# A change to a kernel

A Trainium2 kernel in Tile for eight cores. Each change is traced through the code before it is run; then its result is given, and at the end why.

## The inputs

From the reference program:

~~~python
kernel_name = 'mk_adj_preln_d1_adj_r2_a94aad'
_drawn_inputs = setup_float32
def setup_float32(seed: int=0):
    np.random.seed(seed)
    _w = jnp.asarray
    def _rec_inputs():
        import jax
        import jax.numpy as jnp
        _gk = jax.random.key(0)
        x = 7.22e-05 + 1 * jax.random.normal(jax.random.fold_in(_gk, 1), (8, 1024, 512), jnp.float32)
        _a = jax.random.bernoulli(jax.random.fold_in(_gk, 2), 0.015625, (8, 1024, 1024))
        _a = jnp.logical_or(_a, jnp.swapaxes(_a, -1, -2))
        _a = jnp.logical_or(_a, jnp.eye(1024, dtype=bool))
        _af = _a.astype(jnp.float32)
        _af = _af * jax.random.uniform(jax.random.fold_in(_gk, 3), (8, 1024, 1024), jnp.float32, 0.05, 4.42607)
        adj = _af
        return (x, adj)
    x, adj = _rec_inputs()
    def _L0_gnn_setup():
        import jax, jax.numpy as jnp
        import numpy as np
        NUM_HEADS = 16
        key = jax.random.key(0)
        ks = jax.random.split(key, 7)
        B, N, D = (16, 256, 512)
        return {'x': jax.random.normal(ks[0], (B, N, D), dtype=jnp.float32), 'spatial_encoding': jax.random.normal(ks[1], (B, N, N), dtype=jnp.float32), 'edge_encoding': jax.random.normal(ks[2], (B, N, N), dtype=jnp.float32), 'Wq': jax.random.normal(ks[3], (D, D), dtype=jnp.float32) * D ** (-0.5), 'Wk': jax.random.normal(ks[4], (D, D), dtype=jnp.float32) * D ** (-0.5), 'Wv': jax.random.normal(ks[5], (D, D), dtype=jnp.float32) * D ** (-0.5), 'Wo': jax.random.normal(ks[6], (D, D), dtype=jnp.float32) * D ** (-0.5)}
    _L0_gnn_all = _L0_gnn_setup()
    _L0_gnn_in = {k: v for k, v in _L0_gnn_all.items() if k in ('Wq', 'Wk', 'Wv', 'Wo')}
    del _L0_gnn_all
    return {'x': x, 'adj': adj, 'L0_gnn_Wq': _L0_gnn_in['Wq'], 'L0_gnn_Wk': _L0_gnn_in['Wk'], 'L0_gnn_Wv': _L0_gnn_in['Wv'], 'L0_gnn_Wo': _L0_gnn_in['Wo']}
def setup_float32(seed=0):
    import zlib
    import numpy as np
    out = dict(_drawn_inputs(seed))
    spreads = {}
    factors = {'L0_gnn_Wq': 3.331, 'L0_gnn_Wk': 3.282}
    for name, (base, spread) in spreads.items():
        noise = np.random.default_rng([zlib.crc32(name.encode()), seed]).standard_normal(out[name].shape)
        drawn = base * np.exp(spread * noise) if base else spread * noise
        out[name] = jnp.asarray(drawn.astype(out[name].dtype))
    for name, factor in factors.items():
        out[name] = (out[name] * factor).astype(out[name].dtype)
    return out
def setup_inputs():
    return {k: jnp.asarray(v).astype(jnp.bfloat16) for k, v in setup_float32(0).items()}
~~~

## The kernel

This version passes the check below.

~~~python
from concourse import mybir
import concourse.bass as bass
import concourse.masks as masks
BF = mybir.dt.bfloat16
F32 = mybir.dt.float32
ACTF = mybir.ActivationFunctionType
ALU = mybir.AluOpType
ET_ = mybir.EngineType
N, D, H, HD = 1024, 512, 16, 32
NT = N // 128
KT = D // 128
HG = 4
CH = 256
NCH = N // CH
SCALE = D ** -0.5
EPS = 1e-5
LAG = 5
FIRST_AV = 7
TAIL = 12
SLACK, URGENT = 0.35, 1.2
ADJ_AT = (16, 20, 24, 28, 32, 36, 40, 44)
ADJ_MAX, REC_MIN, REC_MAX = 16.0, 1e-30, 1e13
OPEN_AT = 44
def input_shard_spec():
    ax = ("core_a", "core_b", "hbm")
    return {"x": (ax, None, None), "adj": (ax, None, None)}
def kernel(tc, ins, outs):
    nc = tc.nc
    x, adj = ins["x"], ins["adj"]
    out = outs[0]
    with (
        tc.sbuf_pool(name="const", bufs=1) as cp,
        tc.psum_pool(name="ps_s", bufs=2) as ps_s,
        tc.psum_pool(name="ps_a", bufs=1) as ps_a,
        tc.psum_pool(name="ps_m", bufs=1) as ps_m,
    ):
        xs = cp.tile([128, NT, D], BF, name="xs")
        xr = x[0].rearrange("(t p) d -> p t d", p=128)
        wall = cp.tile([128, 4, KT, D], BF, name="wall")
        wraw = {nm: wall[:, i] for i, nm in enumerate(("Wk", "Wq", "Wv", "Wo"))}
        wr = {nm: ins["L0_gnn_" + nm][:, :].rearrange("(t p) d -> p t d", p=128) for nm in wraw}
        adjs = cp.tile([128, NT, N], BF, name="adjs")
        ar = adj[0].rearrange("(t p) m -> p t m", p=128)
        for i in range(2):
            nc.sync.dma_start(out=xs[:, 2 * i:2 * i + 2, :], in_=xr[:, 2 * i:2 * i + 2, :])
        for nm in ("Wk", "Wq"):
            nc.sync.dma_start(out=wraw[nm][:, 0, :], in_=wr[nm][:, 0, :])
        nc.sync.dma_start(out=xs[:, 4:8, :], in_=xr[:, 4:8, :])
        nc.sync.dma_start(out=wraw["Wv"], in_=wr["Wv"])
        nc.sync.dma_start(out=adjs[:, 0:2, :], in_=ar[:, 0:2, :])
        nc.sync.dma_start(out=adjs[:, 2:4, :], in_=ar[:, 2:4, :])
        for nm in ("Wk", "Wq"):
            nc.sync.dma_start(out=wraw[nm][:, 1:4, :], in_=wr[nm][:, 1:4, :])
        for c in (2, 3):
            nc.sync.dma_start(out=adjs[:, 2 * c:2 * c + 2, :], in_=ar[:, 2 * c:2 * c + 2, :])
        nc.sync.dma_start(out=wraw["Wo"], in_=wr["Wo"])
        warm = cp.tile([128, 512], BF, name="warm")
        nc.gpsimd.memset(warm[:], 0.0)
        ident = cp.tile([128, 128], BF, name="ident")
        masks.make_identity(nc, ident[:])
        Vx = [[cp.tile([128, 4, 4, HD + 1], BF, name=f"V{g}{q}") for q in range(2)] for g in range(HG)]
        for g in range(HG):
            for q in range(2):
                nc.gpsimd.memset(Vx[g][q][:, :, :, HD:HD + 1], 1.0)
        hT = [[cp.tile([128, 2, 512], BF, name=f"hT{h}{k}") for k in range(2)] for h in range(2)]
        hn = [cp.tile([128, D], BF, name=f"hn{t}") for t in range(NT)]
        wkq = [cp.tile([128, 2, KT, 128], BF, name=f"wkq{g}") for g in range(HG)]
        wT = {nm: cp.tile([128, KT, D], BF, name="T" + nm) for nm in ("Wv", "Wo")}
        qT = [cp.tile([128, N], BF, name=f"qT{g}") for g in range(HG)]
        kT = [cp.tile([128, N], BF, name=f"kT{g}") for g in range(HG)]
        ET = [cp.tile([128, NT, CH], BF, name=f"ET{c}") for c in range(NCH)]
        recs = cp.tile([128, NT, H], F32, name="recs")
        good = cp.tile([128, NT * H + NT], BF, name="good")
        ones = cp.tile([128, 16], BF, name="ones")
        nc.gpsimd.memset(ones[:], 1.0)
        flag_all = cp.tile([1, 8, 16], F32, name="flag_all")
        flag_i = cp.tile([1, 1], mybir.dt.int32, name="flag_i")
        with (
            tc.sbuf_pool(name="work", bufs=2) as wp,
            tc.sbuf_pool(name="pp", bufs=9) as pp,
            tc.manual_schedule(engines={ET_.PE, ET_.Activation, ET_.DVE, ET_.Pool, ET_.SP}),
        ):
            def dummy(n, pool=None, name="misc"):
                p = (pool or ps_m).tile([128, 512], F32, name=name)
                for i in range(n):
                    nc.tensor.matmul(p[:], warm[:, 0:128], warm[:], start=True, stop=True, skip_group_check=True)
            sts = [cp.tile([128, 4, 6], F32, name=f"st{hf}") for hf in range(2)]
            def bn(t):
                nc.vector.bn_stats(sts[t // 4][:, t % 4, :], xs[:, t, :])
            def ln_stats(hf):
                ts = range(hf * 4, hf * 4 + 4)
                st = sts[hf]
                mv = wp.tile([128, 4, 2], F32, name="mv")
                for j, t in enumerate(ts):
                    nc.vector.bn_aggr(mv[:, j, :], st[:, j, :])
                ve = wp.tile([128, 4], F32, name="ve")
                nc.vector.tensor_scalar(ve[:], mv[:, :, 1], EPS, None, op0=ALU.add)
                sd = wp.tile([128, 4], F32, name="sd")
                nc.scalar.activation(sd[:], ve[:], ACTF.Sqrt)
                rs = wp.tile([128, 4], F32, name="rs")
                nc.vector.reciprocal(rs[:], sd[:])
                return mv, rs
            def ln_norm(hf, mv, rs, on_act, on_pool):
                nb = wp.tile([128, 4], F32, name="nb")
                nc.vector.scalar_tensor_tensor(nb[:], mv[:, :, 0], -1.0, rs[:], op0=ALU.mult, op1=ALU.mult)
                for j in range(4):
                    t = hf * 4 + j
                    if j in on_act:
                        nc.scalar.activation(hn[t][:], xs[:, t, :], ACTF.Identity, bias=nb[:, j:j + 1],
                                             scale=rs[:, j:j + 1])
                    else:
                        eng = nc.gpsimd if j in on_pool else nc.vector
                        eng.tensor_scalar(hn[t][:], xs[:, t, :], rs[:, j:j + 1], nb[:, j:j + 1],
                                          op0=ALU.mult, op1=ALU.add)
            def trans_h(hf, evac1):
                ps = [ps_m.tile([128, 2, 512], BF, name="misc"), ps_a.tile([128, 2, 512], BF, name="po")]
                for j in range(4):
                    for kt in range(KT):
                        nc.tensor.transpose(ps[kt // 2][:, kt % 2, j * 128:(j + 1) * 128],
                                            hn[hf * 4 + j][:, kt * 128:(kt + 1) * 128], ident[:])
                nc.vector.tensor_scalar(hT[hf][0][:], ps[0][:], 0.0, None, op0=ALU.max)
                evac1(hT[hf][1][:], ps[1][:])
            def relu_act(o, i):
                nc.scalar.activation(o, i, ACTF.Relu)
            def relu_dve(o, i):
                nc.vector.tensor_scalar(o, i, 0.0, None, op0=ALU.max)
            bank = {"pool": (ps_m, "misc")}
            done = {(0, 0, 0), (1, 0, 0)}
            def bank_tile(shape, dt):
                pool, name = bank["pool"]
                return pool.tile(shape, dt, name=name)
            def job_kq(g, copy=nc.vector.tensor_copy):
                p = {}
                def step(i):
                    if i == 0:
                        p[0] = bank_tile([128, 2, KT, 128], BF)
                    nm = ("Wk", "Wq")[i]
                    for kt in range(KT):
                        nc.tensor.transpose(p[0][:, i, kt, :], wraw[nm][:, g, kt * 128:(kt + 1) * 128], ident[:])
                    if i == 1:
                        copy(wkq[g][:], p[0][:])
                return [lambda i=i: step(i) for i in range(2)]
            def job_trans(nm, kh, copy=nc.vector.tensor_copy):
                p = {}
                def step(k2):
                    if k2 == 0:
                        p[0] = bank_tile([128, 2, 512], BF)
                    kt = kh * 2 + k2
                    for ot in range(KT):
                        nc.tensor.transpose(p[0][:, k2, ot * 128:(ot + 1) * 128],
                                            wraw[nm][:, ot, kt * 128:(kt + 1) * 128], ident[:])
                    if k2 == 1:
                        copy(wT[nm][:, kh * 2:kh * 2 + 2, :], p[0][:])
                        done.add((nm, kh))
                return [lambda i=i: step(i) for i in range(2)]
            def job_proj(which, g, hf):
                p = {}
                dst = (kT, qT)[which]
                def step(kt):
                    if kt == 0:
                        p[0] = bank_tile([128, 512], F32)
                    nc.tensor.matmul(p[0][:], wkq[g][:, which, kt, :], hT[hf][kt // 2][:, kt % 2, :],
                                     start=kt == 0, stop=kt == KT - 1)
                    if kt == KT - 1:
                        nc.vector.tensor_copy(dst[g][:, hf * 512:(hf + 1) * 512], p[0][:])
                        done.add((which, g, hf))
                return [lambda i=i: step(i) for i in range(KT)]
            def job_v(g, q):
                p = {}
                def step(j):
                    if j == 0:
                        p[0] = bank_tile([128, 4, 4, HD], F32)
                    for kt in range(KT):
                        nc.tensor.matmul(p[0][:, j], hT[q][kt // 2][:, kt % 2, j * 128:(j + 1) * 128],
                                         wT["Wv"][:, kt, g * 128:(g + 1) * 128],
                                         start=j == 0 and kt == 0, stop=j == 3 and kt == KT - 1,
                                         skip_group_check=True)
                    if j == 3:
                        nc.vector.tensor_copy(Vx[g][q][:, :, :, 0:HD], p[0][:])
                        done.add(("v", g, q))
                return [lambda i=i: step(i) for i in range(4)]
            def make_E(c):
                p = ps_s.tile([128, NT, CH], BF, name="s")
                for mt in range(NT):
                    for j in range(2):
                        nc.tensor.transpose(p[:, mt, j * 128:(j + 1) * 128],
                                            adjs[:, 2 * c + j, mt * 128:(mt + 1) * 128], ident[:])
                nc.scalar.activation(ET[c][:], p[:], ACTF.Exp, scale=2.0)
            def run(job):
                for s in job:
                    s()
            bank["pool"] = (ps_s, "s")
            dummy(8)
            for t in range(4):
                bn(t)
            mv0, rs0 = ln_stats(0)
            run(job_kq(0, copy=nc.scalar.copy))
            ln_norm(0, mv0, rs0, (2,), (3,))
            bn(4)
            bn(5)
            dummy(3, ps_s, "s")
            trans_h(0, relu_act)
            run(job_trans("Wv", 0, nc.scalar.copy))
            bn(6)
            bn(7)
            pk = ps_m.tile([128, 512], F32, name="misc")
            pq = ps_a.tile([128, 512], F32, name="po")
            for w, p in ((0, pk), (1, pq)):
                for kt in range(KT):
                    nc.tensor.matmul(p[:], wkq[0][:, w, kt, :], hT[0][kt // 2][:, kt % 2, :],
                                     start=kt == 0, stop=kt == KT - 1)
            mv1, rs1 = ln_stats(1)
            nc.scalar.copy(qT[0][:, 0:512], pq[:])
            nc.vector.tensor_copy(kT[0][:, 0:512], pk[:])
            ln_norm(1, mv1, rs1, (), (3,))
            BLK = [(0, 256), (256, 256), (512, 256), (768, 256), (768, 128), (896, 128)]
            phases = ([(c, 0) for c in (0, 1, 2, 3)]
                      + [(0, 1), (1, 1), (0, 2), (1, 2), (0, 3), (2, 1), (1, 3), (2, 2), (2, 3)]
                      + [(c, g) for c in (4, 5) for g in range(1, HG)])
            tiles = [(c, g, tp, h) for c, g in phases for tp in range(NT * BLK[c][1] // 512) for h in range(4)]
            units = [tiles[i:i + 3] for i in range(0, len(tiles), 3)]
            NU = len(units)
            fill = [[2, job_proj(0, 0, 1)], [5, job_trans("Wv", 1)], [6, job_v(0, 0)], [8, job_v(0, 1)],
                    [10, job_proj(1, 0, 1)]]
            for g, d in ((1, 20), (2, 31), (3, 41)):
                fill += [[d, job_kq(g)], [d, job_proj(0, g, 0)], [d, job_proj(1, g, 0)], [d, job_proj(0, g, 1)],
                         [d + 4, job_v(g, 0)], [d + 5, job_v(g, 1)]]
            fill += [[47, job_proj(1, 1, 1)], [48, job_trans("Wo", 0)], [48, job_trans("Wo", 1)]]
            fill += [[57, job_proj(1, 2, 1)], [63, job_proj(1, 3, 1)]]
            E_AT = {1: 0, 5: 1, 10: 2, 15: 3}
            state = {"P": {}, "po": None, "oT": {}, "lag": 0.0, "nav": 0}
            def geom(c, tp):
                n0, w = BLK[c]
                nk = 512 // w
                return n0, w, [tp * nk + k for k in range(nk)]
            def do_S(u):
                needed = {k for c, g, tp, h in units[u] for m in geom(c, tp)[2]
                          for k in ((0, g, m // 4), (1, g, BLK[c][0] // 512))}
                while not needed <= done:
                    one_step(u, True)
                ps = ps_s.tile([128, 3, 512], F32, name="s")
                n = len(units[u])
                for k in range(4):
                    for j, (c, g, tp, h) in enumerate(units[u]):
                        n0, w, mts = geom(c, tp)
                        if k >= len(mts):
                            continue
                        mt = mts[k]
                        nc.tensor.matmul(ps[:, j, k * w:(k + 1) * w],
                                         kT[g][h * 32:(h + 1) * 32, mt * 128:(mt + 1) * 128],
                                         qT[g][h * 32:(h + 1) * 32, n0:n0 + w],
                                         start=k == 0, stop=k == len(mts) - 1, skip_group_check=True)
                P = pp.tile([128, 3, 512], BF, name="P")
                nc.scalar.activation(P[:, 0:n], ps[:, 0:n], ACTF.Exp, scale=SCALE)
                state["P"][u] = P
            def do_mult(u):
                P = state["P"][u]
                eng = nc.gpsimd if (u % 4 == 3 and u < NU - TAIL) else nc.vector
                j = 0
                while j < len(units[u]):
                    c, g, tp, h = units[u][j]
                    e = j
                    while e < len(units[u]) and units[u][e][:3] == (c, g, tp):
                        e += 1
                    n0, w, mts = geom(c, tp)
                    eb = ET[n0 // CH][:, mts[0]:mts[-1] + 1, n0 % CH:n0 % CH + w]
                    Pv = P[:, j:e].rearrange("p j (k n) -> p j k n", n=w)
                    if e - j > 1:
                        eng.tensor_tensor(Pv, Pv, eb.unsqueeze(1).to_broadcast([128, e - j, len(mts), w]),
                                          op=ALU.mult)
                    else:
                        eng.tensor_tensor(Pv[:, 0], Pv[:, 0], eb, op=ALU.mult)
                    j = e
            av = [(u, j) for u in range(NU) for j in range(len(units[u]))]
            def do_AV(it):
                left = 4
                state["nav"] = 0
                while av and left and max(av[0][0] + (LAG if av[0][0] < NU - TAIL else 2), FIRST_AV) <= it:
                    u, j = av[0]
                    c, g, tp, h = units[u][j]
                    n0, w, mts = geom(c, tp)
                    if not {("v", g, m // 4) for m in mts} <= done:
                        break
                    av.pop(0)
                    left -= 1
                    state["nav"] += 1
                    P = state["P"][u]
                    if tp == 0 and h == 0:
                        state["po"] = ps_a.tile([128, w // 128, 4, HD + 1], F32, name="po")
                    po = state["po"]
                    for k, mt in enumerate(mts):
                        for nt in range(w // 128):
                            nc.tensor.matmul(po[:, nt, h, :], P[:, j, k * w + nt * 128:k * w + nt * 128 + 128],
                                             Vx[g][mt // 4][:, mt % 4, h, :],
                                             start=(mt == 0 and h == 0 and nt == 0),
                                             stop=(mt == NT - 1 and h == 3 and nt == w // 128 - 1),
                                             skip_group_check=True)
                    if mts[-1] == NT - 1 and h == 3:
                        end_phase(c, g)
                        break
            def end_phase(c, g):
                print("DBG end", c, g, state["it"], "fill", len(fill), [(j[0], len(j[1])) for j in fill[:6]])
                po = state["po"]
                ntn = BLK[c][1] // 128
                t0 = BLK[c][0] // 128
                rec = recs[:, t0:t0 + ntn, g * 4:g * 4 + 4]
                nc.vector.reciprocal(rec, po[:, :, :, HD])
                on = wp.tile([128, ntn, 4, HD], BF, name=f"on{ntn}")
                nc.vector.tensor_tensor(on[:], po[:, :, :, 0:HD],
                                        rec.unsqueeze(3).to_broadcast([128, ntn, 4, HD]), op=ALU.mult)
                add_job(1, 1, [lambda: phase_T(c, g, on)])
            later = []
            def add_job(wait, slack, job):
                later.append((state["it"] + wait, [state["it"] + wait + slack, job]))
            def release(it, force=False):
                for item in list(later):
                    if item[0] <= it or force:
                        later.remove(item)
                        at = 1 if fill and len(fill[0]) == 3 else 0
                        while at < len(fill) and fill[at][0] <= item[1][0]:
                            at += 1
                        fill.insert(at, item[1])
            oTt = [cp.tile([128, HG, 128], BF, name=f"oT{t}") for t in range(NT)]
            def phase_T(c, g, on):
                n0, w = BLK[c]
                ntn = w // 128
                p = bank_tile([128, ntn, 128], BF)
                for nt in range(ntn):
                    nc.tensor.transpose(p[:, nt, :], on[:, nt].rearrange("p h d -> p (h d)"), ident[:])
                for nt in range(ntn):
                    nc.vector.tensor_copy(oTt[n0 // 128 + nt][:, g, :], p[:, nt, :])
                done.add((c, g))
                if g == HG - 1 and c < len(BLK) - 1:
                    y = wp.tile([128, ntn, D], BF, name=f"y{ntn}")
                    for nt in range(ntn):
                        add_job(1, 2 + nt, job_out(c, nt, ntn, y))
            def job_out(c, nt, ntn, y):
                p = {}
                t = BLK[c][0] // 128 + nt
                def step(g):
                    if g == 0:
                        p[0] = bank_tile([128, 512], F32)
                    nc.tensor.matmul(p[0][:], oTt[t][:, g, :], wT["Wo"][:, g, :], start=g == 0, stop=g == HG - 1)
                    if g == HG - 1:
                        nc.vector.tensor_tensor(y[:, nt, :], p[0][:], xs[:, t, :], op=ALU.add)
                        if nt == ntn - 1:
                            sends.append((state["it"] + 1, c, y))
                return [lambda i=i: step(i) for i in range(HG)]
            def last_out(gs):
                t = NT - 1
                if gs[0] == 0:
                    state["fin"] = ps_s.tile([128, 512], F32, name="s")
                    nc.tensor.matmul(state["fin"][:], ident[:], xs[:, t, :], start=True, stop=False)
                for g in gs:
                    nc.tensor.matmul(state["fin"][:], oTt[t][:, g, :], wT["Wo"][:, g, :], start=False,
                                     stop=g == HG - 1)
                if gs[-1] == HG - 1:
                    y = wp.tile([128, 1, D], BF, name="y1")
                    nc.scalar.copy(y[:, 0, :], state["fin"][:])
                    exchange(len(BLK) - 1, y)
            sends = []
            land2 = cp.tile([128, 8, 2, D], BF, name="land2")
            adjv = adjs[:].rearrange("p t (h d) -> p t h d", h=2)
            wallv = wall[:].rearrange("p w (a t) d -> p (w a) t d", t=2)
            wallo = wall[:].rearrange("p w (a t) d -> p (w a) t d", t=1)
            slots_of = {0: adjv, 1: wallv, 2: land2[:], 4: wallo[:, 0:8], 5: wallo[:, 8:16]}
            outs_of = {0: adjs[:], 1: wall[:], 2: land2[:], 4: wall[:, 0:2], 5: wall[:, 2:4]}
            sem_of = {0: 0, 1: 1, 2: 2, 4: 0, 5: 1}
            state["cc"] = None
            def adj_step(i):
                u16 = mybir.dt.uint16
                f = land2[:].rearrange("p r t d -> p (r t d)").rearrange("p (t m) -> p t m", t=NT)
                if i < 4:
                    b = f[:, 2 * i:2 * i + 2, :]
                    nc.vector.tensor_scalar(b.bitcast(u16), adjs[:, 2 * i:2 * i + 2, :].bitcast(u16), 0x7FFF, None,
                                            op0=ALU.bitwise_and)
                    nc.vector.tensor_tensor(b[:, :, 0:512], b[:, :, 0:512], b[:, :, 512:1024], op=ALU.max)
                elif i < 6:
                    b = f[:, 4 * (i - 4):4 * (i - 4) + 4, :]
                    nc.vector.tensor_tensor(b[:, :, 0:256], b[:, :, 0:256], b[:, :, 256:512], op=ALU.max)
                elif i == 6:
                    for w in (128, 64):
                        nc.vector.tensor_tensor(f[:, :, 0:w], f[:, :, 0:w], f[:, :, w:2 * w], op=ALU.max)
                else:
                    am = wp.tile([128, NT], F32, name="am")
                    nc.vector.tensor_reduce(am[:], f[:, :, 0:64], axis=mybir.AxisListType.X, op=ALU.max)
                    le = wp.tile([128, NT], F32, name="le")
                    nc.vector.tensor_scalar(le[:], am[:], ADJ_MAX, None, op0=ALU.is_le)
                    nc.vector.scalar_tensor_tensor(good[:, NT * H:], am[:], 0.0, le[:], op0=ALU.is_gt, op1=ALU.mult)
            def flag():
                rf = recs[:].rearrange("p t h -> p (t h)")
                le = wp.tile([128, NT * H], F32, name="rle")
                nc.vector.tensor_scalar(le[:], rf, REC_MAX, None, op0=ALU.is_le)
                nc.vector.scalar_tensor_tensor(good[:, 0:NT * H], rf, REC_MIN, le[:], op0=ALU.is_ge, op1=ALU.mult)
                gm = wp.tile([128, 1], BF, name="gm")
                nc.vector.tensor_reduce(gm[:], good[:], axis=mybir.AxisListType.X, op=ALU.min)
                p = ps_m.tile([1, 16], F32, name="misc")
                nc.tensor.matmul(p[:], gm[:], ones[:], start=True, stop=True)
                mine = wp.tile([1, 16], F32, name="flag")
                nc.vector.tensor_scalar(mine[:], p[:], 127.5, None, op0=ALU.is_lt)
                cc = state["h"]
                inc = cc.remote_dma_broadcast_einops(flag_all[:], mine[:], remote_sem=cc.sems[2],
                                                     repeat="R p f -> S p R f")
                cc.wait_inc(cc.sems[2], inc, acquire=[flag_all[:]])
                nc.vector.tensor_reduce(flag_i[:], flag_all[:, :, 0], axis=mybir.AxisListType.X, op=ALU.max)
            def open_cc(blocks):
                if state["cc"]:
                    state["cc"].__exit__(None, None, None)
                state["cc"] = tc.collective(replica_groups=[list(range(8))],
                                            shared_outs=[outs_of[c] for c in blocks] + [flag_all[:]] * (len(blocks) == 2),
                                            sems=3)
                state["h"] = state["cc"].__enter__()
            def exchange(c, y):
                print("DBG exch", c, state["it"], NU)
                n0, w = BLK[c]
                cc = state["h"]
                recv = cc.sems[sem_of[c]]
                slots = slots_of[c]
                inc = cc.remote_dma_broadcast_einops(slots, y[:], remote_sem=recv, repeat="R p t d -> S p R t d")
                cc.wait_inc(recv, inc, acquire=[outs_of[c]])
                for r in range(8):
                    nc.sync.dma_start(out=out[r, n0:n0 + w].rearrange("(t p) d -> p t d", p=128), in_=slots[:, r])
                if c == 2:
                    open_cc((4, 5))
            banks = [(ps_m, "misc"), (ps_a, "po")]
            ended = {"misc": -1, "po": -1}
            def pick_bank(it):
                for b in banks[:2 if it < FIRST_AV - 1 else 1]:
                    if ended[b[1]] < it:
                        return b
                return None
            def one_step(it, force=False):
                job = fill[0]
                if len(job) == 2:
                    b = pick_bank(it) or (banks[0] if force else None)
                    if b is None:
                        return False
                    bank["pool"] = b
                    job.append(b[1])
                s = job[1].pop(0)
                if not job[1]:
                    fill.pop(0)
                    ended[job[2]] = it
                s()
                return True
            def run_fill(it):
                budget = 1.33 + (1.76 if it in E_AT else 0.0)
                used = state["lag"] + 0.38 + 0.2 * state["nav"] + (0.9 if it in E_AT else 0.0)
                while fill and used + 0.22 <= budget + (SLACK if fill[0][0] > it + 2 else URGENT if it < NU - 8 else 9):
                    if not one_step(it):
                        break
                    used += 0.22
                state["lag"] = max(0.0, used - budget)
            it = 0
            while it < NU or av or fill or later:
                state["it"] = it
                if it < NU:
                    do_S(it)
                if it == 1:
                    trans_h(1, relu_dve)
                if it in E_AT:
                    make_E(E_AT[it])
                do_AV(it)
                if it >= NU and "fin" not in state and (len(BLK) - 1, 1) in done:
                    last_out([0, 1])
                if it >= OPEN_AT and not state["cc"] and {("Wo", 0), ("Wo", 1)} <= done:
                    open_cc((0, 1, 2))
                if 0 < it <= NU:
                    release(it)
                    run_fill(it)
                elif it:
                    release(it, True)
                    while fill:
                        one_step(it, True)
                        release(it, True)
                for item in list(sends):
                    if item[0] <= it or it >= NU:
                        sends.remove(item)
                        exchange(*item[1:])
                if 0 < it <= NU:
                    do_mult(it - 1)
                if it in ADJ_AT:
                    adj_step(ADJ_AT.index(it))
                it += 1
            last_out([2, 3] if 'fin' in state else [0, 1, 2, 3])
            flag()
            state["cc"].__exit__(None, None, None)
        fl = nc.values_load(flag_i[0:1, 0:1], min_val=0, max_val=1)
        with tc.If(fl != 0):
            exact(tc, x, ar, out, xs, qT, kT, Vx, wT["Wo"], ident, adjs, ps_s, ps_a, ps_m)
def exact(tc, x, ar, out, xs, qT, kT, Vx, woT, ident, land, ps_s, ps_a, ps_m):
    nc = tc.nc
    AX = mybir.AxisListType.X
    with tc.sbuf_pool(name="slow", bufs=2) as sp, tc.sbuf_pool(name="slow1", bufs=1) as sp1:
        y = sp1.tile([128, NT, D], BF, name="y")
        for t in range(NT):
            a2 = sp.tile([128, N], BF, name="a2")
            nc.sync.dma_start(out=a2[:], in_=ar[:, t, :])
            nc.vector.tensor_scalar(a2[:], a2[:], 2.0, None, op0=ALU.mult)
            on = sp.tile([128, H, HD], BF, name="on")
            for h in range(H):
                g, r = h // 4, (h % 4) * 32
                s = ps_s.tile([128, 2, 512], F32, name="s")
                for j in range(2):
                    nc.tensor.matmul(s[:, j], qT[g][r:r + 32, t * 128:(t + 1) * 128],
                                     kT[g][r:r + 32, j * 512:(j + 1) * 512], start=True, stop=True)
                a = sp.tile([128, N], F32, name="a")
                nc.vector.scalar_tensor_tensor(a[:], s[:].rearrange("p j n -> p (j n)"), SCALE, a2[:],
                                               op0=ALU.mult, op1=ALU.add)
                st = sp.tile([128, 6], F32, name="st")
                nc.vector.tensor_reduce(st[:, 0:1], a[:], axis=AX, op=ALU.max)
                nc.vector.tensor_reduce(st[:, 1:2], a[:], axis=AX, op=ALU.min)
                nc.vector.scalar_tensor_tensor(st[:, 2:3], st[:, 1:2], -1.0, st[:, 0:1], op0=ALU.mult, op1=ALU.max)
                nc.vector.tensor_scalar(st[:, 3:4], st[:, 0:1], -1.0, None, op0=ALU.mult)
                P = sp.tile([128, N], BF, name="P")
                nc.scalar.activation(P[:], a[:], ACTF.Exp, bias=st[:, 3:4], accum_out=st[:, 4:5])
                nc.vector.reciprocal(st[:, 5:6], st[:, 4:5])
                nc.vector.scalar_tensor_tensor(st[:, 5:6], st[:, 2:3], 0.0, st[:, 5:6], op0=ALU.is_gt, op1=ALU.mult)
                pt = ps_m.tile([128, NT, 128], BF, name="misc")
                for mt in range(NT):
                    nc.tensor.transpose(pt[:, mt, :], P[:, mt * 128:(mt + 1) * 128], ident[:])
                PT = sp.tile([128, NT, 128], BF, name="PT")
                nc.vector.tensor_copy(PT[:], pt[:])
                o = ps_a.tile([128, HD], F32, name="po")
                for mt in range(NT):
                    nc.tensor.matmul(o[:], PT[:, mt, :], Vx[h // 4][mt // 4][:, mt % 4, h % 4, 0:HD], start=mt == 0, stop=mt == NT - 1)
                nc.vector.tensor_scalar(on[:, h, :], o[:], st[:, 5:6], None, op0=ALU.mult)
            ot = ps_m.tile([128, HG, 128], BF, name="misc")
            for g in range(HG):
                nc.tensor.transpose(ot[:, g, :], on[:, 4 * g:4 * g + 4, :].rearrange("p h d -> p (h d)"), ident[:])
            oT = sp.tile([128, HG, 128], BF, name="oT")
            nc.vector.tensor_copy(oT[:], ot[:])
            w = ps_a.tile([128, D], F32, name="po")
            for g in range(HG):
                nc.tensor.matmul(w[:], oT[:, g, :], woT[:, g, :], start=g == 0, stop=g == HG - 1)
            nc.vector.tensor_tensor(y[:, t, :], w[:], xs[:, t, :], op=ALU.add)
        slots = land[:].rearrange("p t (h d) -> p t h d", h=2)
        for c in range(NCH):
            with tc.collective(replica_groups=[list(range(8))], shared_outs=[land[:]], sems=1) as cc:
                inc = cc.remote_dma_broadcast_einops(slots, y[:, 2 * c:2 * c + 2, :], remote_sem=cc.sems[0],
                                                     repeat="R p t d -> S p R t d")
                cc.wait_inc(cc.sems[0], inc, acquire=[land[:]])
            for r in range(8):
                nc.sync.dma_start(out=out[r, c * CH:(c + 1) * CH].rearrange("(t p) d -> p t d", p=128),
                                  in_=slots[:, r])
~~~

## The check

Each version is built for the chip and then run in the instruction-level simulator with its race detector on. The run must end, and the outputs must be finite and agree with the reference within bounds. A version can fail by a data race, a semaphore race, a deadlock, NaN or inf, wrong values, a read of memory that it has not written, or a refusal by the build. The simulator fills memory that was never written with NaN and refuses most reads of bytes that still belong to an earlier tile. Tile gives a tile its slot at its first write; tiles of one tag take their slots in the order in which the code first writes them, while other ready work may be reordered; a deadlock over slots is found when the kernel is built. The race detector takes semaphore waits and drains, with what follows from them, as order. Queue order serves between TensorE's matmuls and transposes, except in the row-tile case below; on another engine it does not order a compute instruction's write after an earlier compute instruction's read, whatever the distance. It also counts as data races, when nothing orders them, two engines on one PSUM bank and 32-partition quadrant, reads included; two matmuls from different row tiles of one tiling mode into one bank and quadrant; and two Pool instructions in which different Q7 cores both read or both write the same 16 partitions, the cores being counted from each operand's start partition. A wait on an engine's compute instruction covers its earlier compute instructions. Most reads of SBUF or PSUM bytes last written under another tensor's name are refused, padding included.

## Change 1, to the kernel above

~~~diff
--- before.py
+++ after.py
@@ -17,7 +17,7 @@
 LAG = 5
 FIRST_AV = 7
 TAIL = 12
-SLACK, URGENT = 0.35, 1.2
+SLACK, URGENT = 0.35, 0.7
 ADJ_AT = (16, 20, 24, 28, 32, 36, 40, 44)
 ADJ_MAX, REC_MIN, REC_MAX = 16.0, 1e-30, 1e13
 OPEN_AT = 44
@@ -446,10 +446,14 @@
             def run_fill(it):
                 budget = 1.33 + (1.76 if it in E_AT else 0.0)
                 used = state["lag"] + 0.38 + 0.2 * state["nav"] + (0.9 if it in E_AT else 0.0)
-                while fill and used + 0.22 <= budget + (SLACK if fill[0][0] > it + 2 else URGENT if it < NU - 8 else 9):
+                n = 0
+                while fill and n < (2 if 7 < it < NU - 8 and fill[0][0] > it + 2 else 4) and used + 0.22 <= budget + (SLACK if fill[0][0] > it + 2 else URGENT if it < NU - 8 else 9):
                     if not one_step(it):
                         break
                     used += 0.22
+                    n += 1
+                if n == 0 and FIRST_AV < it < NU and pick_bank(it) and not (fill and len(fill[0]) == 3):
+                    dummy(1)
                 state["lag"] = max(0.0, used - budget)
             it = 0
             while it < NU or av or fill or later:
~~~

### Trace

1. The hunks.
- Hunk 1: `URGENT` goes from 1.2 to 0.7. It is read only in `run_fill`; no buffer or shape changes.
- Hunk 2a: a counter `n` caps steps at 2 when `7 < it < NU - 8` and the head's key exceeds `it + 2`, else at 4.
- Hunk 2b: `dummy(1)` writes a new `misc` tile (ps_m, bufs=1, [128,512] F32 = 2 KiB, one bank) from `warm`, when no step ran, `FIRST_AV < it < NU`, `pick_bank(it)` is true and the head is not partly run.

2. Sizes. Tiles are 13 phases of 16 and 6 of 8: 208 + 48 = 256, so NU = 86. The two `s` slots have 3 banks each, plus misc 1 and po 1: 8 banks. The dummy fits the existing tag.

3. Can `dummy` take misc from a live job? A started job has length 3 and sits at `fill[0]`; `release` uses `at = 1` in that case, so nothing is inserted ahead of it. The guard `len(fill[0]) == 3` excludes it. For it ≥ 8, `banks[:1]` leaves only misc, so po is untouched. `phase_T` and every other job finish misc with a DVE copy emitted before the dummy; Tile makes the matmul wait for that read. No live tile is displaced.

4. Does the dummy collide in PSUM? `warm` is memset at the start and read under its own name; operands are bf16, output F32 with 512 columns, K=128, one row tile. The next misc writer is TensorE too, also with 128 rows, and the PSUM page of the Trainium skill says matmul writes land in issue order. Later groups begin with `start`, whose flag clears the stale bits. Nothing reads the dummy. The 32-row S matmuls use `s` banks. Closed.

5. Can the dummy make a cycle? PE waits on a DVE evacuation emitted earlier. That evacuation sits behind `do_mult` of earlier units, which need Exp outputs of S matmuls already ahead on PE. No edge goes forward.

6. Does slower filling starve AV? Early trips, all capped at 4: it 1 runs `job_proj(0,0,1)`; it 2 both Wv steps and two of V(0,0); it 3 the rest and two of V(0,1); it 4 finishes V(0,1) and starts `proj(1,0,1)`; it 5 finishes that and runs kq(1). AV starts at it 7, so V(0,*) is ready, and po was last used at it 5, before AV's first po tile.

7. Middle trips. With nav 3, used starts at 0.98 against 1.33, about 1.6 steps a trip from the carried lag, with either URGENT. From it 6 a finished job blocks a new one in `run_fill` until the next trip (`ended < it`), so `run_fill` never exceeds 4 steps a trip anyway; only the cap of 2 bites. V(1,*) falls near it 17, needed near 26. A late job is forced by `do_S`: unit 32 forces keys up to 31, unit 48 those up to 47 (V(3,*) at 45 and 46 included), unit 58 or 59 up to 57, unit 64 up to 63. V(2,*) at 35, 36 is forced by unit 42's group 3 at the latest, and normally comes well before AV needs it at 37. With 9 P slots against LAG 5, there are a few units of room.

8. Is `on` (bufs=2) exhausted by late `phase_T`? 256-wide phases end about every 5.3 trips, so a delay over 10 trips would be needed; the forcing prevents it. In the tail, 128-wide phases end mostly every 2 trips, while at it ≥ 78 urgent allowance 9 lets a whole 4-step job run each trip: cap 4 costs nothing, and few keys precede `phase_T`. The margin is smaller here but positive.

9. Collective order. Could `open_cc` precede `adj_step(7)` at it 44, which reads `land2`? Some 92 scheduled steps plus phase_T jobs precede Wo's completion; about 86 steps fit by it 44, and the change only slows this. Wo's key 48 precedes any `job_out`, so wT is written first and the handle exists before `exchange(0)`. Blocks 0, 1, 2 then 4 stay in key order, so `open_cc((4, 5))` still comes between. Readers of the weights in `wall` all come before Wo's end.

10. Termination: past NU, `one_step(it, True)` still drains everything, so no job is lost.

11. Weighing. The riskiest new access is the dummy's write of the single misc slot; the `len(fill[0]) == 3` test with `ended[...] < it` keeps it between jobs, and Tile's wait on the last copy orders it. Remaining doubt is slot pressure from delayed fill. Values are unchanged; the forecast is a pass.

Verdict before the run: it passes the check (chance of passing: 86 in 100).

### Result

The version passed the check.

## Why change 1 passed

A near version deadlocked:

~~~text
concourse.bass_interp.DeadlockException: Deadlock detected!
Tile misc_565 (needed by I-566, InstMatmult from kernel.py::86) is waiting for a slot of tag 'misc' (without tag= or offset=, a tile's tag is its name) of pool 'ps_m' (bufs=1); all of that tag's slots are held by misc_535.
If the tiles on a line above must be live at the same time, raise bufs= for their tag or give some of them another tag.
Core 0, ins I-569, InstMatmult from kernel.py::249 deadlocked waiting for instruction I-566, InstMatmult from kernel.py::86 to start in instruction I-569
[cut]
~~~

From that version to this one:

~~~diff
--- before.py
+++ after.py
@@ -453,5 +453,5 @@
                     used += 0.22
                     n += 1
-                if n == 0 and FIRST_AV < it < NU and pick_bank(it):
+                if n == 0 and FIRST_AV < it < NU and pick_bank(it) and not (fill and len(fill[0]) == 3):
                     dummy(1)
                 state["lag"] = max(0.0, used - budget)
~~~

The easiest break is the new `dummy(1)`: it takes the only slot of tag `misc` in `ps_m` (bufs=1), which a half-run fill job may still hold. A job keeps one PSUM tile over several steps and only its last step emits the DVE instruction that frees it.

Hand count: at `it` 7 `nav` is 4, so `used` starts at 1.18 and two steps of `job_proj(1, 1, 0)` fit, leaving `lag` 0.29. At `it` 8 `used` starts at 1.47, and 1.69 exceeds 1.68, so `n == 0`. `pick_bank` still offers misc, because `ended["misc"]` is 6.

The near version emits the dummy there. Its message says misc_565, for the dummy's matmul I-566, waits for a slot held by misc_535. I-569 at line 249, by count the S matmul of `do_S`, waits for I-566 to start. The job's remaining steps come later on PE, and the DVE copy that frees misc_535 needs them. The message names no job, but the tag has one slot and by the hand count this job's tile is the last `misc` tile written before the dummy, so misc_535 is that tile.

`not (fill and len(fill[0]) == 3)` prevents it: a started job has its bank appended, so its length is 3, and `release` inserts behind it with `at = 1`. The dummy therefore comes only between jobs, when the previous tile's last reader is already emitted. The rule about slots is the message's; the guard is in the code.

On a chip. No chip run of this version is shown, and a pass in the simulator leaves that open.

The trace in hindsight. The forecast was right. Step 3 decided it, naming the guard, the insertion at 1 and the single bank from trip 8; step 5 supplied the absence of a forward edge.

Step 8 is false in "the forcing prevents it": `do_S` forces the head of `fill` only until its projection keys are done, the last being `job_proj(1, 3, 1)`, needed by unit 64 (first tile 192). After that nothing in `do_S` forces a `phase_T` job; its near key, at `it + 2` when added, and the one-step length keep it prompt. Step 3's "every other job finish misc with a DVE copy" fails for `job_out`, which ends in a DVE add.

NU = 86, 92 steps up to Wo and the early trips recount correctly. Steps 7 to 9 rested on averaged rates; the pass settles those slot-pressure and `open_cc` timing doubts for the simulator.

To carry over. When a filler instruction takes a tile from a one-slot tag that multi-step jobs also use, check that it can be emitted only when no job is partly run, by tracing a trip in which the budget stops a job midway.
